# A change to a kernel

A Trainium2 kernel in Tile for eight cores. Each change is traced through the code before it is run; then its result is given, and at the end why.

## The inputs

From the reference program:

~~~python
kernel_name = 'mk_seq_postln_d1_jaxref_r8_7fd003'
~~~

The reference program's inputs, by name, type and shape, before any split over the cores:

~~~text
L0_attn_x: bfloat16 [8, 256, 128]
L0_ffn_wqkv: bfloat16 [2, 128, 1536]
L0_ffn_q_scale: bfloat16 [2, 64]
L0_ffn_k_scale: bfloat16 [2, 64]
L0_ffn_wo: bfloat16 [2, 512, 128]
L0_ffn_ln_g: bfloat16 [2, 128]
L0_ffn_ln_b: bfloat16 [2, 128]
L0_ffn_w1: bfloat16 [2, 128, 682]
L0_ffn_b1: bfloat16 [2, 682]
L0_ffn_w2: bfloat16 [2, 341, 128]
L0_ffn_b2: bfloat16 [2, 128]
~~~

## The kernel

This version passes the check below.

~~~python
import math
from contextlib import ExitStack
import ml_dtypes
import numpy as np
import concourse.bass as bass
from concourse import mybir
F32 = mybir.dt.float32
BF = mybir.dt.bfloat16
ALU = mybir.AluOpType
ACT = mybir.ActivationFunctionType
AX = mybir.AxisListType
NEG = -1.0e30
LN_EPS = 1e-5
SS_SCALE = float(2.0**20)
R_BACK = float(2.0**10)
R_CLIP = 1e12 / R_BACK
LN_EXP_SET = "natural_log_exp_and_others"
GELU_SET = "gelu_and_others"
CT1 = 136
def input_shard_spec():
    return {"L0_attn_x": (("core_a", "core_b", "hbm"), None, None)}
def _consts():
    p = np.arange(128)
    ident = np.eye(128, dtype=np.float32)
    m0 = np.where((p[None, :] <= p[:, None]) & (p[:, None] - p[None, :] <= 64), 0.0, NEG)
    m1 = np.full((128, 128), NEG)
    for q in range(64):
        for c in range(64):
            if c <= q:
                m1[q, c] = 0.0
                m1[64 + q, 64 + c] = 0.0
            if c >= q:
                m1[q, 64 + c] = 0.0
                m1[64 + q, c] = 0.0
    cen = ident - 1.0 / 128.0
    ones_mean = np.full((128, 128), 1.0 / 128.0)
    mask4 = np.zeros((128, 4))
    mask4[p, (p // 8) % 4] = 1.0
    ind = np.zeros((128, 2))
    ind[:64, 0] = 1.0
    ind[64:, 1] = 1.0
    one = np.ones((128, 2))
    pack = [ident, mask4, ind, one, m0, m0.T, m1, m1.T, cen, ones_mean, 2 * ident]
    names = ["ident", "mask4", "ind", "one", "m0", "mt0", "m1", "mt1", "cen", "mean", "two"]
    offs, o = {}, 0
    for n, a in zip(names, pack):
        offs[n] = (o, a.shape[1])
        o += a.shape[1]
    arr = np.concatenate(pack, axis=1).astype(ml_dtypes.bfloat16)
    n = 256
    dh = 64
    half = np.arange(0, dh, 2, dtype=np.float64)
    inv = 1.0 / 10000.0 ** (half / dh)
    t = np.arange(n, dtype=np.float64)
    fr = t[:, None] * inv[None, :]
    base = (half + 0.4 * dh) / (1.4 * dh)
    sc = base[None, :] ** ((t - n // 2) / 32.0)[:, None]
    cos, sin = np.cos(fr), np.sin(fr)
    tab = np.zeros((2, 128, 2, 2, 64))
    for s, f in ((0, sc * 8.0), (1, 1.0 / sc)):
        f = f * R_BACK
        c2 = np.concatenate([cos * f, cos * f], axis=1)
        s2 = np.concatenate([sin * f, -sin * f], axis=1)
        tab[:, :, 0, s, :] = c2.reshape(2, 128, 64)
        tab[:, :, 1, s, :] = s2.reshape(2, 128, 64)
    tab = tab.transpose(1, 0, 2, 3, 4).reshape(128, 512).astype(np.float32)
    return arr, offs, tab
def kernel(tc, ins, outs):
    nc = tc.nc
    E = mybir.EngineType
    with ExitStack() as st:
        sb = st.enter_context(tc.tile_pool(name="sb", bufs=1))
        wk = st.enter_context(tc.tile_pool(name="wk", bufs=2))
        ps = st.enter_context(tc.tile_pool(name="ps", bufs=8, space=bass.MemoryType.PSUM))
        st.enter_context(tc.manual_schedule(engines={E.PE, E.Activation, E.DVE, E.Pool, E.SP}))
        _body(tc, nc, sb, wk, ps, ins, outs)
def _body(tc, nc, sb, wk, ps, ins, outs):
    x_in = ins["L0_attn_x"]
    wqkv_in, wo_in = ins["L0_ffn_wqkv"], ins["L0_ffn_wo"]
    w1_in, w2_in = ins["L0_ffn_w1"], ins["L0_ffn_w2"]
    carr, offs, tabarr = _consts()
    cdram = nc.inline_tensor(carr, name="consts_bf")
    tdram = nc.inline_tensor(tabarr, name="rope_tab")
    def bank(shape, dt=F32):
        return ps.tile(shape, dt, name="bank")
    V, S, G, T = nc.vector, nc.scalar, nc.gpsimd, nc.tensor
    mm = T.matmul
    acc = dict(start=False, stop=True, skip_group_check=True)
    ct1 = sb.tile([128, CT1], BF, name="ct1")
    ct2 = sb.tile([128, carr.shape[1] - CT1], BF, name="ct2")
    xt = sb.tile([128, 2, 128], BF, name="xt")
    nc.scalar.dma_start(out=ct1[:], in_=cdram[:, 0:CT1])
    nc.sync.dma_start(out=xt[:], in_=x_in[0].rearrange("(p two) d -> p two d", two=2))
    S.preload_act_table_set(LN_EXP_SET)
    def C(n):
        o, w = offs[n]
        return ct1[:, o : o + w] if o < CT1 else ct2[:, o - CT1 : o - CT1 + w]
    ident = C("ident")
    W, WO, W1, W2 = [], [], [], []
    for l in range(2):
        W.append(sb.tile([128, 3, 8, 64], BF, name=f"wqkv{l}"))
        WO.append(sb.tile([128, 4, 128], BF, name=f"wo{l}"))
        W1.append(sb.tile([128, 2, 384], BF, name=f"w1_{l}"))
        W2.append(sb.tile([128, 3, 128], BF, name=f"w2_{l}"))
    tabf = sb.tile([128, 512], F32, name="tabf")
    qsk = sb.tile([128, 2, 2, 64], BF, name="qsk")
    lnr = sb.tile([4, 128], BF, name="lnr")
    b1r = sb.tile([1, 2, 2, 384], BF, name="b1r")
    b2r = sb.tile([1, 2, 128], BF, name="b2r")
    onesz = sb.tile([1, 257], BF, name="onesz")
    xv = sb.tile([128, 16, 9], BF, name="xv")
    H = [sb.tile([128, 257], BF, name=f"h{l}") for l in range(2)]
    OT = [sb.tile([128, 4, 257], BF, name=f"ot{l}") for l in range(2)]
    U = [sb.tile([128, 3, 257], BF, name=f"u{l}") for l in range(2)]
    epst = sb.tile([128, 1], F32, name="epst")
    V.memset(epst[:], LN_EPS)
    mhalf = sb.tile([128, 1], F32, name="mhalf")
    V.memset(mhalf[:], -0.5)
    G.memset(xv[:], 1.0)
    G.memset(onesz[:], 1.0)
    G.memset(onesz[:, 0:1], 0.0)
    G.memset(H[0][:, 0:1], 0.0)
    G.memset(b1r[:, :, :, 341:384], 0.0)
    for l in range(2):
        G.memset(W1[l][:, :, 341:384], 0.0)
        G.memset(W2[l][:, 2, :], 0.0)
        G.memset(OT[l][:, :, 0:1], 0.0)
        G.memset(U[l][:, :, 0:1], 0.0)
    nc.sync.dma_start(out=tabf[:], in_=tdram[:, :])
    for s, nm in ((0, "L0_ffn_q_scale"), (1, "L0_ffn_k_scale")):
        nc.sync.dma_start(out=qsk[:, :, s, :], in_=ins[nm][:, :].unsqueeze(0).to_broadcast([128, 2, 64]))
    nc.sync.dma_start(out=W[0][:].rearrange("p s h d -> p (s h d)"), in_=wqkv_in[0])
    nc.sync.dma_start(out=ct2[:], in_=cdram[:, CT1:])
    for l in range(2):
        if l:
            nc.sync.dma_start(out=W[l][:].rearrange("p s h d -> p (s h d)"), in_=wqkv_in[l])
        for g in range(2):
            nc.sync.dma_start(
                out=WO[l][64 * g : 64 * g + 64, :, :],
                in_=wo_in[l, 256 * g : 256 * g + 256, :].rearrange("(i d) m -> d i m", d=64),
            )
        nc.sync.dma_start(out=W1[l][:, :, 0:341], in_=w1_in[l].rearrange("p (s c) -> p s c", s=2))
        if not l:
            nc.sync.dma_start(out=lnr[0:2, :], in_=ins["L0_ffn_ln_g"][:, :])
            nc.sync.dma_start(out=lnr[2:4, :], in_=ins["L0_ffn_ln_b"][:, :])
            nc.sync.dma_start(
                out=b1r[:, :, :, 0:341], in_=ins["L0_ffn_b1"][:, :].rearrange("l (s c) -> l s c", s=2).unsqueeze(0)
            )
            nc.sync.dma_start(out=b2r[:], in_=ins["L0_ffn_b2"][:, :].unsqueeze(0))
        nc.sync.dma_start(out=W2[l][:, 0:2, :], in_=w2_in[l, 0:256, :].rearrange("(c p) m -> p c m", p=128))
        nc.sync.dma_start(out=W2[l][0:85, 2, :], in_=w2_in[l, 256:341, :])
    def ln_tok(src_ap, out_ap, tag):
        stt = wk.tile([128, 6], F32, name="bst_" + tag)
        V.bn_stats(stt[:], src_ap)
        mv = wk.tile([128, 2], F32, name="bmv_" + tag)
        V.bn_aggr(mv[:], stt[:])
        r = wk.tile([128, 1], F32, name="rs_" + tag)
        if tag == "z":
            ve = wk.tile([128, 1], F32, name="ve_" + tag)
            G.tensor_tensor(ve[:], mv[:, 1:2], epst[:], op=ALU.add)
            G.tensor_tensor(r[:], ve[:], mhalf[:], op=ALU.pow)
        else:
            lv = wk.tile([128, 1], F32, name="lv_" + tag)
            S.activation(lv[:], mv[:, 1:2], ACT.Ln, bias=epst[:])
            S.activation(r[:], lv[:], ACT.Exp, scale=-0.5)
        V.tensor_scalar(out_ap, src_ap, mv[:, 0:1], r[:], op0=ALU.subtract, op1=ALU.mult)
    x0 = sb.tile([128, 2, 128], BF, name="x0")
    xTs = sb.tile([128, 128], BF, name="xTs")
    xm4 = sb.tile([128, 4, 128], BF, name="xm4")
    pxT = [bank([128, 128]), bank([128, 128])]
    for b in pxT:
        mm(b[:], xt[:, 0, :], ident, start=True, stop=True)
    S.activation(xTs[:], pxT[0][:], ACT.Copy)
    V.tensor_tensor(
        xm4[:],
        pxT[1][:].unsqueeze(1).to_broadcast([128, 4, 128]),
        C("mask4").unsqueeze(2).to_broadcast([128, 4, 128]),
        op=ALU.mult,
    )
    S.activation(xv[:, :, 0:8], xt[:, 0, :].rearrange("p (h e) -> p h e", h=16), ACT.Copy)
    sc0 = 1.0 / math.sqrt(8.0)
    negm0 = sb.tile([128, 16], BF, name="negm0")
    P0 = sb.tile([128, 16, 64], BF, name="P0")
    sbk = []
    for rg in range(4):
        b = bank([128, 4, 64])
        sbk.append(b)
        r = slice(32 * rg, 32 * rg + 32)
        for sg in range(2):
            c = slice(64 * sg, 64 * sg + 64)
            mm(b[c, :, :], xTs[r, c], xm4[r, :, c], start=True, stop=True, tile_position=(32 * rg, 64 * sg))
    po = bank([128, 16, 9])
    for rg in range(4):
        V.tensor_reduce(negm0[:, 4 * rg : 4 * rg + 4], sbk[rg][:], axis=AX.X, op=ALU.max, negate=True)
    ln_tok(xt[:, 1, :], x0[:, 1, :], "a")
    def s0_max(rg):
        for sg in range(2):
            c = slice(64 * sg, 64 * sg + 64)
            for j in range(4):
                k = 4 * rg + j
                mm(sbk[rg][c, j, :], negm0[c, k : k + 1].to_broadcast([64, 64]), ident[c, c], **acc)
        S.activation(P0[:, 4 * rg : 4 * rg + 4, :], sbk[rg][:], ACT.Exp, scale=sc0)
    def s0_pv(rg):
        for h in range(4 * rg, 4 * rg + 4):
            for sg in range(2):
                c = slice(64 * sg, 64 * sg + 64)
                mm(po[c, h, :], P0[c, h, :], xv[c, h, :], start=True, stop=True)
    s0_max(0)
    s0_max(1)
    for rg in range(4):
        if rg + 2 < 4:
            s0_max(rg + 2)
        s0_pv(rg)
    rd0 = sb.tile([128, 16], F32, name="rd0")
    V.reciprocal(rd0[:], po[:, :, 8])
    a0 = sb.tile([128, 16, 8], F32, name="a0")
    V.tensor_tensor(a0[:], po[:, :, 0:8], rd0[:].unsqueeze(2).to_broadcast([128, 16, 8]), op=ALU.mult)
    r0 = sb.tile([128, 128], F32, name="r0")
    V.tensor_tensor(r0[:], a0[:].rearrange("p h e -> p (h e)"), xt[:, 0, :], op=ALU.add)
    ln_tok(r0[:], x0[:, 0, :], "b")
    X0T = sb.tile([128, 256], BF, name="X0T")
    pT0 = [bank([128, 2, 128]), bank([128, 2, 128])]
    for b in pT0:
        for par in (1, 0):
            mm(b[:, par, :], x0[:, par, :], ident, start=True, stop=True)
    pv = [b[:].rearrange("p r i -> p i r") for b in pT0]
    S.activation(H[0][0:64, 0:256].rearrange("p (i r) -> p i r", r=2), pv[0][0:64], ACT.Copy)
    V.tensor_copy(H[0][64:128, 1:257].rearrange("p (i r) -> p i r", r=2), pv[1][64:128])
    S.activation(X0T[:].rearrange("p (i r) -> p i r", r=2), pv[0], ACT.Copy)
    lnc = sb.tile([128, 4], F32, name="lnc")
    lbc = sb.tile([128, 2], BF, name="lbc")
    tab, WOC = [None] * 2, [None] * 2
    def prep_tab(l):
        tb = sb.tile([128, 2, 2, 8, 64], BF, name=f"tab{l}")
        tab[l] = tb
        for t in range(2):
            for ab in range(2):
                o = 128 * (2 * t + ab)
                G.tensor_tensor(
                    tb[:, t, ab].rearrange("p (i s) d -> p i (s d)", s=2),
                    tabf[:, o : o + 128].unsqueeze(1).to_broadcast([128, 4, 128]),
                    qsk[:, l, :, :].rearrange("p s d -> p (s d)").unsqueeze(1).to_broadcast([128, 4, 128]),
                    op=ALU.mult,
                )
    def prep_ln():
        plc = bank([128, 4])
        mm(plc[:], lnr[:], ident[0:4, 0:4], start=True, stop=True)
        V.tensor_copy(lnc[:], plc[:])
        V.tensor_copy(lbc[:], plc[:, 2:4])
    def prep_wo(l):
        rs = sb.tile([128, 8], F32, name=f"wors{l}")
        V.tensor_reduce(rs[:], WO[l][:].rearrange("p i (f m) -> p (i f) m", f=2), axis=AX.X, op=ALU.add)
        V.tensor_scalar(rs[:], rs[:], -1.0 / 128.0, None, op0=ALU.mult)
        woc = sb.tile([128, 4, 2, 128], BF, name=f"woc{l}")
        rsv = rs[:].rearrange("p (i f) -> p i f", f=2)
        for f in range(2):
            same = slice(64 * f, 64 * f + 64)
            other = slice(64 - 64 * f, 128 - 64 * f)
            sbc = rsv[:, :, f : f + 1].to_broadcast([128, 4, 64])
            G.tensor_tensor(woc[:, :, f, same], WO[l][:, :, same], sbc, op=ALU.add)
            G.tensor_copy(woc[:, :, f, other], sbc)
        WOC[l] = woc
    QK, VT = {}, {}
    def attention(l, t):
        Hl, Wl, tb = H[l], W[l], tab[l]
        c0 = 128 * t
        hT = Hl[:, c0 : c0 + 128]
        AB = wk.tile([128, 2, 4, 2, 2, 64], BF, name="AB")
        sqs, pqks = [], []
        for g in range(2):
            pqT = bank([128, 4, 128])
            for c in range(4):
                s, h = c % 2, 4 * g + 2 * (c // 2)
                mm(pqT[:, c, :], Wl[:, s, h : h + 2, :].rearrange("p h d -> p (h d)"), hT, start=True, stop=True)
            sq = wk.tile([128, 4, 128], BF, name=f"sq{g}")
            S.activation(sq[:], pqT[:], ACT.Square)
            sqs.append(sq)
        yield
        pss = bank([128, 16])
        for g in range(2):
            pqk = bank([128, 8, 64])
            mm(
                pqk[:].rearrange("p (h s) d -> p h s d", s=2),
                hT,
                Wl[:, 0:2, 4 * g : 4 * g + 4, :].rearrange("p s h d -> p h s d"),
                start=True,
                stop=True,
            )
            for c in range(4):
                k = 8 * g + 4 * (c // 2) + c % 2
                mm(pss[:, k : k + 3 : 2], sqs[g][:, c, :], C("ind"), start=True, stop=True)
            lns = wk.tile([128, 8], F32, name="lns")
            S.activation(lns[:], pss[:, 8 * g : 8 * g + 8], ACT.Ln, scale=SS_SCALE)
            rr = wk.tile([128, 8], F32, name="rr")
            S.activation(rr[:], lns[:], ACT.Exp, scale=-0.5)
            qn = wk.tile([128, 8, 64], BF, name="qn")
            V.scalar_tensor_tensor(
                qn[:], rr[:].unsqueeze(2).to_broadcast([128, 8, 64]), R_CLIP, pqk[:], op0=ALU.min, op1=ALU.mult
            )
            A = AB[:, 0, :, :, g, :].rearrange("p i s d -> p (i s) d")
            B = AB[:, 1, :, :, g, :].rearrange("p i s (f e) -> p (i s) f e", f=2)
            V.tensor_tensor(A, qn[:], tb[:, t, 0], op=ALU.mult)
            for f in range(2):
                es, eo = slice(32 * f, 32 * f + 32), 1 - f
                V.tensor_tensor(B[:, :, eo, :], qn[:, :, es], tb[:, t, 1, :, es], op=ALU.mult)
            yield
        pvv = bank([128, 512])
        mm(pvv[:], hT, Wl[:, 2, :, :], start=True, stop=True)
        v = wk.tile([128, 8, 64], BF, name=f"v{t}")
        S.activation(v[:].rearrange("p h d -> p (h d)"), pvv[:], ACT.Copy)
        VT[t] = v
        if t == 1:
            pvm = bank([128, 512])
            mm(pvm[0:64, :], Hl[:, 128:192], Wl[:, 2, :, :], start=True, stop=True)
            mm(pvm[64:128, :], Hl[:, 64:128], Wl[:, 2, :, :], start=True, stop=True)
            vm = wk.tile([128, 8, 64], BF, name="vmix")
            S.activation(vm[:].rearrange("p h d -> p (h d)"), pvm[:], ACT.Copy)
        yield
        qk = wk.tile([128, 4, 2, 128], BF, name=f"qk{t}")
        QK[t] = qk
        for hf in range(2):
            pr = bank([128, 2, 2, 128])
            for ii in range(2):
                i = 2 * hf + ii
                for s in range(2):
                    mm(pr[:, ii, s, :], AB[:, 0, i, s].rearrange("p g d -> p (g d)"), ident, start=True, stop=False)
                    mm(pr[:, ii, s, :], AB[:, 1, i, s].rearrange("p g d -> p (g d)"), ident, start=False, stop=True)
            S.activation(qk[:, 2 * hf : 2 * hf + 2, :, :], pr[:], ACT.Copy)
        yield
        k0 = QK[0]
        mS, mT = (C("m0"), C("mt0")) if t == 0 else (C("m1"), C("mt1"))
        negm = wk.tile([128, 8], BF, name="negm")
        pSs = []
        for g in range(2):
            pS = bank([128, 4, 128])
            mm(pS[:], ident, mS.unsqueeze(1).to_broadcast([128, 4, 128]), start=True, stop=True)
            pSs.append(pS)
        for g in range(2):
            gr = slice(64 * g, 64 * g + 64)
            pS = pSs[g]
            for i in range(4):
                if t == 0:
                    mm(pS[:, i, :], qk[gr, i, 0, :], qk[gr, i, 1, :], **acc)
                else:
                    mm(pS[:, i, 0:64], qk[gr, i, 0, :], qk[gr, i, 1, 0:64], **acc)
                    mm(pS[0:64, i, 64:128], qk[gr, i, 0, 0:64], k0[gr, i, 1, 64:128], **acc)
                    mm(pS[64:128, i, 64:128], qk[gr, i, 0, 64:128], qk[gr, i, 1, 64:128], **acc)
            V.tensor_reduce(negm[:, 4 * g : 4 * g + 4], pS[:], axis=AX.X, op=ALU.max, negate=True)
        pSTs = []
        for g in range(2):
            pST = bank([128, 4, 128])
            mm(pST[:], ident, mT.unsqueeze(1).to_broadcast([128, 4, 128]), start=True, stop=True)
            pSTs.append(pST)
        for g in range(2):
            gr = slice(64 * g, 64 * g + 64)
            pST = pSTs[g]
            for i in range(4):
                if t == 0:
                    mm(pST[:, i, :], qk[gr, i, 1, :], qk[gr, i, 0, :], **acc)
                else:
                    mm(pST[0:64, i, :], qk[gr, i, 1, 0:64], qk[gr, i, 0, :], **acc)
                    mm(pST[64:128, i, 0:64], k0[gr, i, 1, 64:128], qk[gr, i, 0, 0:64], **acc)
                    mm(pST[64:128, i, 64:128], qk[gr, i, 1, 64:128], qk[gr, i, 0, 64:128], **acc)
        yield
        PT = []
        for g in range(2):
            for i in range(4):
                k = 4 * g + i
                mm(pSTs[g][:, i, :], negm[:, k : k + 1].to_broadcast([128, 128]), ident, **acc)
            pt = wk.tile([128, 4, 128], BF, name=f"pt{g}")
            S.activation(pt[:], pSTs[g][:], ACT.Exp)
            PT.append(pt)
        yield
        pd = bank([128, 8])
        pn = bank([128, 4, 128])
        for g in range(2):
            gr = slice(64 * g, 64 * g + 64)
            for i in range(4):
                mm(pd[:, 4 * g + i : 4 * g + i + 1], PT[g][:, i, :], C("one")[:, 0:1], start=True, stop=True)
            for i in range(4):
                h = 4 * g + i
                if t == 0:
                    mm(pn[gr, i, :], v[:, h, :], PT[g][:, i, :], start=True, stop=True)
                else:
                    mm(pn[gr, i, 0:64], vm[:, h, :], PT[g][:, i, 0:64], start=True, stop=True)
                    mm(pn[gr, i, 64:128], v[:, h, :], PT[g][:, i, 64:128], start=True, stop=True)
        rd = wk.tile([128, 8], BF, name="rd")
        with nc.allow_low_precision(reason="softmax denominators multiply bf16 values"):
            V.reciprocal(rd[:], pd[:])
        nsb = wk.tile([128, 4, 128], BF, name="nsb")
        S.activation(nsb[:], pn[:], ACT.Copy)
        pR = bank([128, 4, 128])
        for g in range(2):
            for i in range(4):
                k = 4 * g + i
                mm(pR[64 * g : 64 * g + 64, i, :], rd[:, k : k + 1].to_broadcast([128, 64]), ident, start=True, stop=True)
        V.tensor_tensor(OT[l][:, :, 1 + c0 : 129 + c0], nsb[:], pR[:], op=ALU.mult)
        yield
    PGA = {}
    def ffn_bias(l, t):
        pg = bank([128, 3, 128])
        pa = bank([128, 3, 128])
        for pp, s in ((pg, 1), (pa, 0)):
            for c in range(3):
                cs = slice(128 * c, 128 * c + 128)
                mm(pp[:, c, :], b1r[0:1, l, s, cs], onesz[0:1, 1:129], start=(c == 0), stop=True, skip_group_check=True)
                mm(pp[:, c, :], W1[l][:, s, cs], lbc[:, l : l + 1].to_broadcast([128, 128]), **acc)
        PGA[t] = pg, pa
    def ffn_a(l, t):
        c0 = 128 * t
        ph = bank([128, 128])
        mm(ph[:], C("cen"), H[l][:, c0 : c0 + 128], start=True, stop=False)
        for f in range(2):
            o = c0 + 1 - f
            for i in range(4):
                mm(ph[:], WOC[l][:, i, f, :], OT[l][:, i, o : o + 128], start=False, stop=(f == 1 and i == 3))
        sq = wk.tile([128, 128], BF, name="hsq")
        S.activation(sq[:], ph[:], ACT.Square)
        pvr = bank([128, 128])
        mm(pvr[:], C("mean"), sq[:], start=True, stop=True)
        lv = wk.tile([128, 128], F32, name="hlv")
        S.activation(lv[:], pvr[:], ACT.Ln, bias=epst[:])
        r = wk.tile([128, 128], F32, name="hrs")
        S.activation(r[:], lv[:], ACT.Exp, scale=-0.5)
        hn = wk.tile([128, 128], BF, name="hn")
        V.scalar_tensor_tensor(hn[:], ph[:], lnc[:, l : l + 1], r[:], op0=ALU.mult, op1=ALU.mult)
        yield
        pg, pa = PGA[t]
        for pp, s in ((pg, 1), (pa, 0)):
            for c in range(3):
                mm(pp[:, c, :], W1[l][:, s, 128 * c : 128 * c + 128], hn[:], **acc)
    def ffn_b(l, t):
        pg, pa = PGA[t]
        c0 = 128 * t
        gl = wk.tile([128, 3, 128], BF, name="gl")
        S.activation(gl[:], pg[:], ACT.Gelu)
        V.tensor_tensor(U[l][:, :, 1 + c0 : 129 + c0], pa[:], gl[:], op=ALU.mult)
    def next_h(l, t):
        c0 = 128 * t
        ph = bank([128, 128])
        mm(ph[:], ident, H[l][:, c0 : c0 + 128], start=True, stop=True)
        for f in range(2):
            rows = slice(64 * f, 64 * f + 64)
            o = c0 + 1 - f
            mm(ph[rows, :], b2r[0:1, l, rows], onesz[0:1, o : o + 128], **acc)
            for i in range(4):
                mm(ph[rows, :], WO[l][:, i, rows], OT[l][:, i, o : o + 128], **acc)
            for c in range(3):
                mm(ph[rows, :], W2[l][:, c, rows], U[l][:, c, o : o + 128], **acc)
        V.tensor_copy(H[l + 1][:, c0 : c0 + 128], ph[:])
    mine = sb.tile([128, 2, 128], BF, name="mine")
    def final_a(t):
        c = slice(1 + 128 * t, 129 + 128 * t)
        pz = bank([128, 128])
        mm(pz[:], X0T[:, 128 * t : 128 * t + 128], C("two"), start=True, stop=False)
        for l in range(2):
            mm(pz[:], onesz[0:1, 1:129], b2r[0:1, l, :], start=False, stop=False)
            for i in range(4):
                mm(pz[:], OT[l][:, i, c], WO[l][:, i, :], start=False, stop=False)
        for k in range(3):
            mm(pz[:], U[0][:, k, c], W2[0][:, k, :], start=False, stop=False)
        return pz
    def final_b(t, pz):
        c = slice(1 + 128 * t, 129 + 128 * t)
        for k in range(3):
            mm(pz[:], U[1][:, k, c], W2[1][:, k, :], start=False, stop=(k == 2))
        ln_tok(pz[:], mine[:, t, :], "z")
    def interleave(a, b, skew):
        ga, gb = [a, b]
        n = 0
        da = db = False
        while not (da and db):
            if not da:
                da = next(ga, "end") == "end"
            if n >= skew and not db:
                db = next(gb, "end") == "end"
            n += 1
    prep_tab(0)
    prep_wo(0)
    prep_tab(1)
    prep_wo(1)
    prep_ln()
    for l in range(2):
        interleave(attention(l, 0), attention(l, 1), 2)
        fa = [ffn_a(l, t) for t in range(2)]
        for t in range(2):
            ffn_bias(l, t)
            next(fa[t])
        S.preload_act_table_set(GELU_SET)
        for t in range(2):
            next(fa[t], None)
            ffn_b(l, t)
        if l == 0:
            S.preload_act_table_set(LN_EXP_SET)
            for t in range(2):
                next_h(l, t)
        else:
            pz = [final_a(t) for t in range(2)]
            for t in range(2):
                final_b(t, pz[t])
    every = sb.tile([128, 8, 2, 128], BF, name="every")
    with tc.collective(replica_groups=[list(range(8))], shared_outs=[every[:]], sems=1) as cc:
        (recv,) = cc.sems
        cc.remote_dma_broadcast_einops(
            every[:].rearrange("p r t d -> p r (t d)"),
            mine[:].rearrange("p t d -> p (t d)"),
            remote_sem=recv,
            repeat="R p f -> S p R f",
        )
        cc.wait_inc(recv, 16, acquire=[every[:]])
    o = outs[0]
    for t in range(2):
        eng = nc.sync if t == 0 else nc.scalar
        eng.dma_start(
            out=o[:, 128 * t : 128 * t + 128, :].rearrange("r p d -> p r d"),
            in_=every[:, :, t, :],
        )
~~~

## The check

Each version is built for the chip and then run in the instruction-level simulator with its race detector on. The run must end, and the outputs must be finite and agree with the reference within bounds. A version can fail by a data race, a semaphore race, a deadlock, NaN or inf, wrong values, a read of memory that it has not written, or a refusal by the build. The simulator fills memory that was never written with NaN and refuses most reads of bytes that still belong to an earlier tile. Tile gives a tile its slot at its first write; tiles of one tag take their slots in the order in which the code first writes them, while other ready work may be reordered; a deadlock over slots is found when the kernel is built. The race detector takes semaphore waits and drains, with what follows from them, as order. Queue order serves between TensorE's matmuls and transposes, except in the row-tile case below; on another engine it does not order a compute instruction's write after an earlier compute instruction's read, whatever the distance. It also counts as data races, when nothing orders them, two engines on one PSUM bank and 32-partition quadrant, reads included; two matmuls from different row tiles of one tiling mode into one bank and quadrant; and two Pool instructions in which different Q7 cores both read or both write the same 16 partitions, the cores being counted from each operand's start partition. A wait on an engine's compute instruction covers its earlier compute instructions. Most reads of SBUF or PSUM bytes last written under another tensor's name are refused, padding included.

## Change 1, to the kernel above

~~~diff
--- before.py
+++ after.py
@@ -40,8 +40,8 @@
     ind[:64, 0] = 1.0
     ind[64:, 1] = 1.0
     one = np.ones((128, 2))
-    pack = [ident, mask4, ind, one, m0, m0.T, m1, m1.T, cen, ones_mean, 2 * ident]
-    names = ["ident", "mask4", "ind", "one", "m0", "mt0", "m1", "mt1", "cen", "mean", "two"]
+    pack = [ident, mask4, ind, one, m0, m0.T, m1, m1.T, cen, ones_mean]
+    names = ["ident", "mask4", "ind", "one", "m0", "mt0", "m1", "mt1", "cen", "mean"]
     offs, o = {}, 0
     for n, a in zip(names, pack):
         offs[n] = (o, a.shape[1])
@@ -106,8 +106,9 @@
     qsk = sb.tile([128, 2, 2, 64], BF, name="qsk")
     lnr = sb.tile([4, 128], BF, name="lnr")
     b1r = sb.tile([1, 2, 2, 384], BF, name="b1r")
-    b2r = sb.tile([1, 2, 128], BF, name="b2r")
-    onesz = sb.tile([1, 257], BF, name="onesz")
+    b2r = sb.tile([2, 2, 128], BF, name="b2r")
+    b2f = sb.tile([1, 128], BF, name="b2f")
+    onesz = sb.tile([2, 257], BF, name="onesz")
     xv = sb.tile([128, 16, 9], BF, name="xv")
     H = [sb.tile([128, 257], BF, name=f"h{l}") for l in range(2)]
     OT = [sb.tile([128, 4, 257], BF, name=f"ot{l}") for l in range(2)]
@@ -119,6 +120,8 @@
     G.memset(xv[:], 1.0)
     G.memset(onesz[:], 1.0)
     G.memset(onesz[:, 0:1], 0.0)
+    G.memset(onesz[0:1, 0:1], 1.0)
+    G.memset(b2r[:], 0.0)
     G.memset(H[0][:, 0:1], 0.0)
     G.memset(b1r[:, :, :, 341:384], 0.0)
     for l in range(2):
@@ -146,7 +149,10 @@
             nc.sync.dma_start(
                 out=b1r[:, :, :, 0:341], in_=ins["L0_ffn_b1"][:, :].rearrange("l (s c) -> l s c", s=2).unsqueeze(0)
             )
-            nc.sync.dma_start(out=b2r[:], in_=ins["L0_ffn_b2"][:, :].unsqueeze(0))
+            for f in range(2):
+                fs = slice(64 * f, 64 * f + 64)
+                nc.sync.dma_start(out=b2r[f : f + 1, :, fs], in_=ins["L0_ffn_b2"][:, fs].unsqueeze(0))
+            nc.sync.dma_start(out=b2f[:], in_=ins["L0_ffn_b2"][1:2, :])
         nc.sync.dma_start(out=W2[l][:, 0:2, :], in_=w2_in[l, 0:256, :].rearrange("(c p) m -> p c m", p=128))
         nc.sync.dma_start(out=W2[l][0:85, 2, :], in_=w2_in[l, 256:341, :])
     def ln_tok(src_ap, out_ap, tag):
@@ -164,6 +170,12 @@
             S.activation(lv[:], mv[:, 1:2], ACT.Ln, bias=epst[:])
             S.activation(r[:], lv[:], ACT.Exp, scale=-0.5)
         V.tensor_scalar(out_ap, src_ap, mv[:, 0:1], r[:], op0=ALU.subtract, op1=ALU.mult)
+    RS = [None, None]
+    def prep_rs(l):
+        rs = sb.tile([128, 8], F32, name=f"wors{l}")
+        V.tensor_reduce(rs[:], WO[l][:].rearrange("p i (f m) -> p (i f) m", f=2), axis=AX.X, op=ALU.add)
+        V.tensor_scalar(rs[:], rs[:], -1.0 / 128.0, None, op0=ALU.mult)
+        RS[l] = rs
     x0 = sb.tile([128, 2, 128], BF, name="x0")
     xTs = sb.tile([128, 128], BF, name="xTs")
     xm4 = sb.tile([128, 4, 128], BF, name="xm4")
@@ -192,7 +204,6 @@
     po = bank([128, 16, 9])
     for rg in range(4):
         V.tensor_reduce(negm0[:, 4 * rg : 4 * rg + 4], sbk[rg][:], axis=AX.X, op=ALU.max, negate=True)
-    ln_tok(xt[:, 1, :], x0[:, 1, :], "a")
     def s0_max(rg):
         for sg in range(2):
             c = slice(64 * sg, 64 * sg + 64)
@@ -211,6 +222,8 @@
         if rg + 2 < 4:
             s0_max(rg + 2)
         s0_pv(rg)
+    ln_tok(xt[:, 1, :], x0[:, 1, :], "a")
+    prep_rs(0)
     rd0 = sb.tile([128, 16], F32, name="rd0")
     V.reciprocal(rd0[:], po[:, :, 8])
     a0 = sb.tile([128, 16, 8], F32, name="a0")
@@ -218,7 +231,6 @@
     r0 = sb.tile([128, 128], F32, name="r0")
     V.tensor_tensor(r0[:], a0[:].rearrange("p h e -> p (h e)"), xt[:, 0, :], op=ALU.add)
     ln_tok(r0[:], x0[:, 0, :], "b")
-    X0T = sb.tile([128, 256], BF, name="X0T")
     pT0 = [bank([128, 2, 128]), bank([128, 2, 128])]
     for b in pT0:
         for par in (1, 0):
@@ -226,10 +238,9 @@
     pv = [b[:].rearrange("p r i -> p i r") for b in pT0]
     S.activation(H[0][0:64, 0:256].rearrange("p (i r) -> p i r", r=2), pv[0][0:64], ACT.Copy)
     V.tensor_copy(H[0][64:128, 1:257].rearrange("p (i r) -> p i r", r=2), pv[1][64:128])
-    S.activation(X0T[:].rearrange("p (i r) -> p i r", r=2), pv[0], ACT.Copy)
     lnc = sb.tile([128, 4], F32, name="lnc")
     lbc = sb.tile([128, 2], BF, name="lbc")
-    tab, WOC = [None] * 2, [None] * 2
+    tab, WOC, B1C = [None] * 2, [None] * 2, [None] * 2
     def prep_tab(l):
         tb = sb.tile([128, 2, 2, 8, 64], BF, name=f"tab{l}")
         tab[l] = tb
@@ -248,11 +259,8 @@
         V.tensor_copy(lnc[:], plc[:])
         V.tensor_copy(lbc[:], plc[:, 2:4])
     def prep_wo(l):
-        rs = sb.tile([128, 8], F32, name=f"wors{l}")
-        V.tensor_reduce(rs[:], WO[l][:].rearrange("p i (f m) -> p (i f) m", f=2), axis=AX.X, op=ALU.add)
-        V.tensor_scalar(rs[:], rs[:], -1.0 / 128.0, None, op0=ALU.mult)
         woc = sb.tile([128, 4, 2, 128], BF, name=f"woc{l}")
-        rsv = rs[:].rearrange("p (i f) -> p i f", f=2)
+        rsv = RS[l][:].rearrange("p (i f) -> p i f", f=2)
         for f in range(2):
             same = slice(64 * f, 64 * f + 64)
             other = slice(64 - 64 * f, 128 - 64 * f)
@@ -260,6 +268,17 @@
             G.tensor_tensor(woc[:, :, f, same], WO[l][:, :, same], sbc, op=ALU.add)
             G.tensor_copy(woc[:, :, f, other], sbc)
         WOC[l] = woc
+    def prep_bias(l):
+        pb = bank([128, 6])
+        for s in range(2):
+            for c in range(3):
+                k = 3 * s + c
+                cs = slice(128 * c, 128 * c + 128)
+                mm(pb[:, k : k + 1], b1r[0:1, l, s, cs], onesz[0:1, 1:2], start=(k == 0), stop=True, skip_group_check=True)
+                mm(pb[:, k : k + 1], W1[l][:, s, cs], lbc[:, l : l + 1], **acc)
+        b1c = sb.tile([128, 6], BF, name=f"b1c{l}")
+        V.tensor_copy(b1c[:], pb[:])
+        B1C[l] = b1c
     QK, VT = {}, {}
     def attention(l, t):
         Hl, Wl, tb = H[l], W[l], tab[l]
@@ -335,32 +354,33 @@
             pS = bank([128, 4, 128])
             mm(pS[:], ident, mS.unsqueeze(1).to_broadcast([128, 4, 128]), start=True, stop=True)
             pSs.append(pS)
-        for g in range(2):
-            gr = slice(64 * g, 64 * g + 64)
+        grs = [slice(0, 64), slice(64, 128)]
+        for i in range(4):
+            for g, gr in enumerate(grs):
+                mm(pSs[g][:, i, 0:64], qk[gr, i, 0, :], qk[gr, i, 1, 0:64], **acc)
+            for g, gr in enumerate(grs):
+                if t == 1:
+                    mm(pSs[g][0:64, i, 64:128], qk[gr, i, 0, 0:64], k0[gr, i, 1, 64:128], **acc)
+                mm(pSs[g][64:128, i, 64:128], qk[gr, i, 0, 64:128], qk[gr, i, 1, 64:128], **acc)
+        for g in range(2):
             pS = pSs[g]
-            for i in range(4):
-                if t == 0:
-                    mm(pS[:, i, :], qk[gr, i, 0, :], qk[gr, i, 1, :], **acc)
-                else:
-                    mm(pS[:, i, 0:64], qk[gr, i, 0, :], qk[gr, i, 1, 0:64], **acc)
-                    mm(pS[0:64, i, 64:128], qk[gr, i, 0, 0:64], k0[gr, i, 1, 64:128], **acc)
-                    mm(pS[64:128, i, 64:128], qk[gr, i, 0, 64:128], qk[gr, i, 1, 64:128], **acc)
             V.tensor_reduce(negm[:, 4 * g : 4 * g + 4], pS[:], axis=AX.X, op=ALU.max, negate=True)
         pSTs = []
         for g in range(2):
             pST = bank([128, 4, 128])
             mm(pST[:], ident, mT.unsqueeze(1).to_broadcast([128, 4, 128]), start=True, stop=True)
             pSTs.append(pST)
-        for g in range(2):
-            gr = slice(64 * g, 64 * g + 64)
-            pST = pSTs[g]
-            for i in range(4):
-                if t == 0:
-                    mm(pST[:, i, :], qk[gr, i, 1, :], qk[gr, i, 0, :], **acc)
-                else:
-                    mm(pST[0:64, i, :], qk[gr, i, 1, 0:64], qk[gr, i, 0, :], **acc)
-                    mm(pST[64:128, i, 0:64], k0[gr, i, 1, 64:128], qk[gr, i, 0, 0:64], **acc)
-                    mm(pST[64:128, i, 64:128], qk[gr, i, 1, 64:128], qk[gr, i, 0, 64:128], **acc)
+        for i in range(4):
+            if t == 0:
+                for g, gr in enumerate(grs):
+                    mm(pSTs[g][0:64, i, :], qk[gr, i, 1, 0:64], qk[gr, i, 0, :], **acc)
+                    mm(pSTs[g][64:128, i, 64:128], qk[gr, i, 1, 64:128], qk[gr, i, 0, 64:128], **acc)
+            else:
+                for g, gr in enumerate(grs):
+                    mm(pSTs[g][0:64, i, :], qk[gr, i, 1, 0:64], qk[gr, i, 0, :], **acc)
+                    mm(pSTs[g][64:128, i, 0:64], k0[gr, i, 1, 64:128], qk[gr, i, 0, 0:64], **acc)
+                for g, gr in enumerate(grs):
+                    mm(pSTs[g][64:128, i, 64:128], qk[gr, i, 1, 64:128], qk[gr, i, 0, 64:128], **acc)
         yield
         PT = []
         for g in range(2):
@@ -374,15 +394,18 @@
         pd = bank([128, 8])
         pn = bank([128, 4, 128])
         for g in range(2):
-            gr = slice(64 * g, 64 * g + 64)
             for i in range(4):
                 mm(pd[:, 4 * g + i : 4 * g + i + 1], PT[g][:, i, :], C("one")[:, 0:1], start=True, stop=True)
-            for i in range(4):
+        for i in range(4):
+            for g, gr in enumerate(grs):
                 h = 4 * g + i
                 if t == 0:
                     mm(pn[gr, i, :], v[:, h, :], PT[g][:, i, :], start=True, stop=True)
                 else:
                     mm(pn[gr, i, 0:64], vm[:, h, :], PT[g][:, i, 0:64], start=True, stop=True)
+            if t == 1:
+                for g, gr in enumerate(grs):
+                    h = 4 * g + i
                     mm(pn[gr, i, 64:128], v[:, h, :], PT[g][:, i, 64:128], start=True, stop=True)
         rd = wk.tile([128, 8], BF, name="rd")
         with nc.allow_low_precision(reason="softmax denominators multiply bf16 values"):
@@ -390,22 +413,13 @@
         nsb = wk.tile([128, 4, 128], BF, name="nsb")
         S.activation(nsb[:], pn[:], ACT.Copy)
         pR = bank([128, 4, 128])
-        for g in range(2):
-            for i in range(4):
+        for i in range(4):
+            for g in range(2):
                 k = 4 * g + i
                 mm(pR[64 * g : 64 * g + 64, i, :], rd[:, k : k + 1].to_broadcast([128, 64]), ident, start=True, stop=True)
         V.tensor_tensor(OT[l][:, :, 1 + c0 : 129 + c0], nsb[:], pR[:], op=ALU.mult)
         yield
     PGA = {}
-    def ffn_bias(l, t):
-        pg = bank([128, 3, 128])
-        pa = bank([128, 3, 128])
-        for pp, s in ((pg, 1), (pa, 0)):
-            for c in range(3):
-                cs = slice(128 * c, 128 * c + 128)
-                mm(pp[:, c, :], b1r[0:1, l, s, cs], onesz[0:1, 1:129], start=(c == 0), stop=True, skip_group_check=True)
-                mm(pp[:, c, :], W1[l][:, s, cs], lbc[:, l : l + 1].to_broadcast([128, 128]), **acc)
-        PGA[t] = pg, pa
     def ffn_a(l, t):
         c0 = 128 * t
         ph = bank([128, 128])
@@ -418,6 +432,11 @@
         S.activation(sq[:], ph[:], ACT.Square)
         pvr = bank([128, 128])
         mm(pvr[:], C("mean"), sq[:], start=True, stop=True)
+        pg = bank([128, 3, 128])
+        pa = bank([128, 3, 128])
+        for pp, s in ((pg, 1), (pa, 0)):
+            mm(pp[:], ident, B1C[l][:, 3 * s : 3 * s + 3].unsqueeze(2).to_broadcast([128, 3, 128]), start=True, stop=True)
+        PGA[t] = pg, pa
         lv = wk.tile([128, 128], F32, name="hlv")
         S.activation(lv[:], pvr[:], ACT.Ln, bias=epst[:])
         r = wk.tile([128, 128], F32, name="hrs")
@@ -425,79 +444,82 @@
         hn = wk.tile([128, 128], BF, name="hn")
         V.scalar_tensor_tensor(hn[:], ph[:], lnc[:, l : l + 1], r[:], op0=ALU.mult, op1=ALU.mult)
         yield
-        pg, pa = PGA[t]
         for pp, s in ((pg, 1), (pa, 0)):
             for c in range(3):
                 mm(pp[:, c, :], W1[l][:, s, 128 * c : 128 * c + 128], hn[:], **acc)
-    def ffn_b(l, t):
-        pg, pa = PGA[t]
-        c0 = 128 * t
         gl = wk.tile([128, 3, 128], BF, name="gl")
         S.activation(gl[:], pg[:], ACT.Gelu)
         V.tensor_tensor(U[l][:, :, 1 + c0 : 129 + c0], pa[:], gl[:], op=ALU.mult)
-    def next_h(l, t):
+    def next_a(l, t):
         c0 = 128 * t
-        ph = bank([128, 128])
-        mm(ph[:], ident, H[l][:, c0 : c0 + 128], start=True, stop=True)
-        for f in range(2):
-            rows = slice(64 * f, 64 * f + 64)
-            o = c0 + 1 - f
-            mm(ph[rows, :], b2r[0:1, l, rows], onesz[0:1, o : o + 128], **acc)
-            for i in range(4):
-                mm(ph[rows, :], WO[l][:, i, rows], OT[l][:, i, o : o + 128], **acc)
-            for c in range(3):
-                mm(ph[rows, :], W2[l][:, c, rows], U[l][:, c, o : o + 128], **acc)
-        V.tensor_copy(H[l + 1][:, c0 : c0 + 128], ph[:])
+        n = 128 + t
+        ph = bank([128, 129])
+        mm(ph[:, 0:n], ident, H[l][:, c0 : c0 + n], start=True, stop=True)
+        mm(ph[:, 0:n], b2r[:, l, :], onesz[:, c0 : c0 + n], **acc)
+        for i in range(4):
+            for f in range(2):
+                rows = slice(64 * f, 64 * f + 64)
+                o = c0 + 1 - f
+                m = 128 + t * f
+                mm(ph[rows, 0:m], WO[l][:, i, rows], OT[l][:, i, o : o + m], **acc)
+        return ph
+    def next_b(l, t, ph):
+        c0 = 128 * t
+        n = 128 + t
+        for c in range(3):
+            for f in range(2):
+                rows = slice(64 * f, 64 * f + 64)
+                o = c0 + 1 - f
+                m = 128 + t * f
+                mm(ph[rows, 0:m], W2[l][:, c, rows], U[l][:, c, o : o + m], **acc)
+        V.tensor_copy(H[l + 1][:, c0 : c0 + n], ph[:, 0:n])
     mine = sb.tile([128, 2, 128], BF, name="mine")
     def final_a(t):
         c = slice(1 + 128 * t, 129 + 128 * t)
         pz = bank([128, 128])
-        mm(pz[:], X0T[:, 128 * t : 128 * t + 128], C("two"), start=True, stop=False)
-        for l in range(2):
-            mm(pz[:], onesz[0:1, 1:129], b2r[0:1, l, :], start=False, stop=False)
-            for i in range(4):
-                mm(pz[:], OT[l][:, i, c], WO[l][:, i, :], start=False, stop=False)
-        for k in range(3):
-            mm(pz[:], U[0][:, k, c], W2[0][:, k, :], start=False, stop=False)
+        mm(pz[:], onesz[0:1, 1:129], b2f[:], start=True, stop=True)
+        for hh in H:
+            mm(pz[:], hh[0:64, 128 * t : 128 * t + 128], ident[0:64, :], **acc)
+        for hh in H:
+            mm(pz[:], hh[64:128, c], ident[64:128, :], **acc)
+        for i in range(4):
+            mm(pz[:], OT[1][:, i, c], WO[1][:, i, :], **acc)
         return pz
     def final_b(t, pz):
         c = slice(1 + 128 * t, 129 + 128 * t)
         for k in range(3):
-            mm(pz[:], U[1][:, k, c], W2[1][:, k, :], start=False, stop=(k == 2))
+            mm(pz[:], U[1][:, k, c], W2[1][:, k, :], **acc)
         ln_tok(pz[:], mine[:, t, :], "z")
-    def interleave(a, b, skew):
-        ga, gb = [a, b]
-        n = 0
-        da = db = False
-        while not (da and db):
-            if not da:
-                da = next(ga, "end") == "end"
-            if n >= skew and not db:
-                db = next(gb, "end") == "end"
-            n += 1
     prep_tab(0)
+    prep_ln()
     prep_wo(0)
-    prep_tab(1)
-    prep_wo(1)
-    prep_ln()
     for l in range(2):
-        interleave(attention(l, 0), attention(l, 1), 2)
-        fa = [ffn_a(l, t) for t in range(2)]
-        for t in range(2):
-            ffn_bias(l, t)
-            next(fa[t])
+        ga = [attention(l, 0), attention(l, 1)]
+        fa = [ffn_a(l, 0), ffn_a(l, 1)]
+        for t in (0, 0, 0, 1, 0, 1, 0, 1, 0, 1, 0, 1):
+            next(ga[t])
+        if l == 0:
+            prep_rs(1)
+            prep_bias(0)
+            prep_tab(1)
+            prep_wo(1)
+        for t in (0, 1, 1):
+            next(ga[t])
+        next(fa[0])
+        next(ga[1])
+        next(fa[1])
         S.preload_act_table_set(GELU_SET)
+        nx = [next_a(l, t) if l == 0 else final_a(t) for t in range(2)]
         for t in range(2):
             next(fa[t], None)
-            ffn_b(l, t)
         if l == 0:
             S.preload_act_table_set(LN_EXP_SET)
             for t in range(2):
-                next_h(l, t)
+                next_b(l, t, nx[t])
+            prep_bias(1)
         else:
-            pz = [final_a(t) for t in range(2)]
             for t in range(2):
-                final_b(t, pz[t])
+                final_b(t, nx[t])
     every = sb.tile([128, 8, 2, 128], BF, name="every")
     with tc.collective(replica_groups=[list(range(8))], shared_outs=[every[:]], sems=1) as cc:
         (recv,) = cc.sems
~~~

### Trace

1. Hunks in order.
 - `_consts`: the `two` block goes from the pack; `ct2` narrows by 128 columns.
 - Tiles: `b2r` becomes [2, 2, 128], `b2f` [1, 128] is new, `onesz` becomes [2, 257].
 - Memsets: `onesz[0:1, 0:1]` to 1, `b2r` to 0.
 - DMA: two masked loads of `b2r`, one of `b2f`.
 - `prep_rs` is split off from `prep_wo`; LN "a" moves after the stage-0 loop; `X0T` goes.
 - `prep_bias` makes `b1c{l}` through one [128, 6] bank.
 - Attention: score, PV and `pR` matmuls are reordered over `g`.
 - `ffn_bias` becomes an identity matmul of `B1C` inside `ffn_a`; `ffn_b` is folded in.
 - `next_h` becomes `next_a`/`next_b`, 129 columns wide for t = 1.
 - `final_a` adds `H[0]` and `H[1]` in 64-row halves instead of `X0T` times `two`.
 - The driver steps the generators by hand.

2. Constants. The pack drops only its last entry, so the other offsets are unchanged and `ct2` still takes `cdram[:, CT1:]`. The only user of `C("two")` was the old `final_a`, which is replaced.

3. Bias rows. `G.memset(onesz[:], 1.0)`, then column 0 to 0, then row 0 column 0 back to 1. Row 0 is all ones and row 1 is 0 followed by 256 ones. `b2r` row f holds b2 only in columns 64f to 64f+63 and zeros elsewhere. For t = 0 the K = 2 product over `onesz[:, 0:128]` adds b2 to rows 0:64 at every column, and to rows 64:128 except at column 0. The old code gave the same with o = 1 and o = 0. Every byte is written by the memset first, under its own name.

4. `prep_rs` and `prep_bias`. `prep_rs(0)` precedes `prep_wo(0)`, and `prep_rs(1)` precedes `prep_wo(1)`, so `RS[l]` is set. `prep_ln` runs before `prep_bias(0)`, so `lbc` is written. In `pb`, k = 0 has `start=True`, clearing the bank's bits on all four quadrants; k = 1 to 5 find clear bits, overwrite with the b1 product, and then add. Columns 3s to 3s+2 match the slice `3 * s : 3 * s + 3`. The bf16 copy reads PSUM and writes SBUF, legal for VectorE.

5. Attention scores, t = 0. Does dropping a block lose a score? `pSs[g][:, i, 0:64]` and `pSs[g][64:128, i, 64:128]` are accumulated; queries 0:64 against keys 64:128 get the mask only. In m0 those have key > query, hence NEG. For the transposed bank, `pSTs[g][64:128, i, 0:64]` is left with mt0, also NEG there. Nothing is lost.

6. Row tiles in attention. `gr` is rows 0:64 for g = 0 and 64:128 for g = 1, issued alternately. Do two row tiles meet in one bank? Each g writes its own `pSs[g]` or `pSTs[g]`, so no bank receives both. In `pn` and `pR` the contraction covers 128 rows and each g has its own quadrants.

7. Generator count and banks. The list of twelve gives ga[0] seven steps and ga[1] five. `(0, 1, 1)` brings 8 and 7, and `next(ga[1])` gives 8, matching the eight yields. The last OT write for t = 1 precedes `next(fa[1])`. Around GELU, `pg` and `pa` for two t are four banks and `next_a` adds two: six of eight. In code order, ga[1]'s last step has `pg`, `pa` of t = 0 and `pd`, `pn`, `pR`: five. No slot cycle shows.

8. `next_a`, t = 0: c0 = 0, n = 128. The read `H[0][:, 0:128]` covers column 0 (memset on all rows), rows 0:64 columns 1:128 and rows 64:128 columns 1:128, all written.

9. `next_a`, t = 1: c0 = 128, n = 129. The line `mm(ph[:, 0:n], ident, H[l][:, c0 : c0 + n], start=True, stop=True)` reads `H[0][:, 128:257]`, so column 256 on all 128 partitions. Who writes column 256 of `H[0]`? The writers are:
 - `G.memset(H[0][:, 0:1], 0.0)`: column 0 only.
 - `S.activation(H[0][0:64, 0:256]...)`: rows 0:64, columns 0 to 255.
 - `V.tensor_copy(H[0][64:128, 1:257]...)`: rows 64:128, columns 1 to 256.
 
 Rows 0:64 of column 256 have no writer. The old `next_h` ended at column 255 and attention reads end at 256 exclusive, so this read is new. `H[0]` has its own name in `sb` with bufs=1, so no other write covers those 64 elements.

10. Could it be harmless, since only rows 64:128 of that column are wanted? The matmul contracts over partitions. Output row 64 at column 128 sums ident[p, 64] times H[p, 256] over all p, and zero times NaN is NaN. So column 128 of `ph` becomes NaN in every row. `next_b` copies it to `H[1][:, 256]`, and `final_a(1)` reads `hh[64:128, 129:257]`, which carries it into the last token. The read is not masked anywhere.

11. The other shifted reads are covered. `U` and `OT` span columns 0:257 with a zeroed column 0; for f = 0, m = 128 from o = 129 ends at 257, and for f = 1, m = 129 from o = 128 also ends at 257.

12. `final_a`. The residual is H0 + H1, and H1 already contains layer 0's attention, FFN and b2, so the sum matches the old one with `b2f` for layer 1. But `hh[0:64, ...]` and then `hh[64:128, ...]` are 64-row matmuls at row tiles 0 and 64, both into all quadrants of `pz`. Is anything between them? The four are issued one after another with no wait on an earlier one. The Trainium skill's PSUM page says that different row tiles may not access one bank at the same time and that software must synchronise them; queue order alone does not serve there. This is a second fault, a data race, in layer 1.

13. Weighing. The unwritten read is certain on every schedule and comes at layer 0's `next_a(0, 1)`, well before the row-tile conflict in `final_a`. It should be met first, either as a read of unwritten bytes or through the NaN that fills them; its nature is the read itself. The forecast is failure by a read of never-written memory, with the `pz` conflict behind it.

Verdict before the run: it reads memory that it has not written, or goes out of bounds (chance of passing: 2 in 100).

### Result

The version read memory that it had not written, or went out of bounds.

~~~text
concourse.bass_interp.WorkerFailure: Worker process crashed during simulation: 1 (exit code 1), 2 (exit code 1), 3 (exit code 1), 4 (exit code 1), 5 (exit code 1), 6 (exit code 1), 7 (exit code 1), 8 (exit code 1)
Worker 1 raised RuntimeError: Attempt to read data for sbuf tensor h0_127 (id: 25) accessed memory that's partially uninitialized
(The other workers' errors are in this exception's `raised`, and on stderr.)
~~~

## Trying a fix

Step 9 found it: `h0_127` is `H[0]`, partly unwritten because rows 0:64 of column 256 have no writer when `next_a(0, 1)` reads that column. One small memset supplies them. Step 12's row-tile conflict in `pz` is mended too, by splitting output columns with full-height contractions.

~~~diff
--- before.py
+++ after.py
@@ -124,4 +124,5 @@
     G.memset(b2r[:], 0.0)
     G.memset(H[0][:, 0:1], 0.0)
+    G.memset(H[0][0:64, 256:257], 0.0)
     G.memset(b1r[:, :, :, 341:384], 0.0)
     for l in range(2):
@@ -480,7 +481,7 @@
         mm(pz[:], onesz[0:1, 1:129], b2f[:], start=True, stop=True)
         for hh in H:
-            mm(pz[:], hh[0:64, 128 * t : 128 * t + 128], ident[0:64, :], **acc)
+            mm(pz[:, 0:64], hh[:, 128 * t : 128 * t + 128], ident[:, 0:64], **acc)
         for hh in H:
-            mm(pz[:], hh[64:128, c], ident[64:128, :], **acc)
+            mm(pz[:, 64:128], hh[:, c], ident[:, 64:128], **acc)
         for i in range(4):
             mm(pz[:], OT[1][:, i, c], WO[1][:, i, :], **acc)
~~~

The memset completes `H[0]`, and `next_b` writes all of column 256 of `H[1]`, so the new full-height reads in `final_a` are covered and finite. The identity's columns 0:64 pick only rows 0:64, and 64:128 only rows 64:128, so the sum is unchanged while no half-height row tiles meet in `pz`. Banks stay at six of eight around GELU. The remaining risk is bf16 rounding of `b1c` and `H[1]`, or a fault the early stop hid. Chance of passing: 85 in 100.

The patched version passed the check.

The run confirms that the patched version passes the whole check in the simulator (not run on a chip). The patch cures the unwritten read: rows 0:64 of column 256 now hold zeros. It costs one more Pool memset and gives up the 64-row contractions of `final_a`, keeping the rest of the change. No run tested either hunk alone, so the `pz` hunk is not proven necessary. Separate banks for the two row halves would also part the row tiles, with one of them copied to SBUF before the add, since a VectorE instruction may take only one tensor input from PSUM.

## Why change 1 failed

The deciding rule is the check's own: a plain matmul like this one may not read bytes never written, whatever weights they meet. Before the change, `next_h` stopped at column 255 and `final_a` took the residual from `X0T`, so the unwritten rows were never an operand.

On a chip (not run) finite stale bytes would cancel, because only rows 64:128 of that column are wanted. A NaN or inf pattern would spoil output column 128.

The trace in hindsight. The forecast was right, and step 9 decided it by listing the writers of the added column. The message confirms the tensor, though not the instruction or the column. The NaN path of step 10 was never reached, since the read itself was refused.

Step 12's second fault was not reached either, because the simulation stopped earlier. The PSUM page supports it. The patched version does not have it: `hh[:, 128 * t : 128 * t + 128]` and `hh[:, c]` are full 128-row operands. The runs leave that doubt unsettled for the failing version.

To carry over. When a matmul's column range is widened by one over a tile whose partition halves are written at shifted offsets, list each half's writers for the new column; zero weights do not excuse reading unwritten rows.
